# A change to a kernel

A Trainium2 kernel in raw Bass. Each change is traced through the code before it is run; then its result is given, and at the end why.

## The inputs

The reference program's inputs, by name, type and shape:

~~~text
x: float32 [8192, 64]
adj: int32 [8192, 8192]
L0_gnn_entity_embs: float32 [8192, 64]
L0_gnn_W: float32 [64, 64]
L0_gnn_a: float32 [128, 1]
L1_gnn_W: float32 [2, 64, 64]
L1_gnn_lin_w: float32 [2, 128, 32]
L1_gnn_lin_b: float32 [2, 32]
L1_gnn_attn: float32 [2, 32, 1]
L1_gnn_mlp_w: float32 [192, 64]
L1_gnn_mlp_b: float32 [64]
~~~

## The kernel

This version passes the check below. Parts that the changes do not touch are left out, as marked.

~~~python
from contextlib import ExitStack
import concourse.bass as bass
from concourse import mybir
ALU = mybir.AluOpType
ACT = mybir.ActivationFunctionType
F32 = mybir.dt.float32
BF16 = mybir.dt.bfloat16
FP8 = mybir.dt.float8e4
I32 = mybir.dt.int32
U8 = mybir.dt.uint8
ONE8 = 56
AX = mybir.AxisListType.X
P = 128
N = 8192
C = 64
HID = 32
CE = C + 1
NT = N // P
# ... lines 19 to 25 stand in the diff
NLAYER = 3
ALPHA = 0.2
# ... lines 28 to 54 stand in the diff
        at.setdefault(u * T_UNITS // UNITS, []).append(u)
    return at
UNIT_AT = unit_slots()
UNIT_AT_0 = {(u + 1) * T_UNITS // UNITS: [u] for u in range(UNITS)}
def build(nc, x, adj, ent, W0, a0, W12, lin_w, lin_b, attn, mlp_w, mlp_b, out):
    with ExitStack() as ctx:
        def sb(name, shape, dt=F32):
            return ctx.enter_context(nc.sbuf_tensor(name, shape, dt))
        def ps(name, shape, dt=F32):
            return ctx.enter_context(nc.psum_tensor(name, shape, dt))
        def sem(name):
            return ctx.enter_context(nc.semaphore(name))
        mask_d = nc.dram_tensor("mask_d", [NB, CH, P, RT * CW], U8).ap()
        uv_d = nc.dram_tensor("uv_d", [NLAYER, 2, N], F32).ap()
        xy_d = nc.dram_tensor("xy_d", [2, N, 2 * C], F32).ap()
        mask = sb("mask", [P, 2, CH, RT, CW], U8)
# ... lines 71 to 78 stand in the diff
        z = sb("z", [P, RT, C])
# ... lines 80 to 90 stand in the diff
        pw = sb("pw", [P, RT, CH])
        w4 = sb("w4", [P, RT])
        ns = sb("ns", [P, RT])
        nm = sb("nm", [P, RT])
# ... lines 95 to 97 left out
        mrow = sb("mrow", [3, 2, BI], BF16)
        rden = sb("rden", [P, RT])
        mom = sb("mom", [P, RT])
        mom2 = sb("mom2", [P, RT])
# ... lines 102 to 108 stand in the diff
        att = sb("att", [C, 2, HID])
        lbx = sb("lbx", [HID, 2, CE])
        attc = sb("attc", [HID, 2, 2])
        wld = xin[0:C, 0:NLAYER, 0:C]
        junk = sb("junk", [P, 2, CW], U8)
        ident = sb("ident", [P, P])
        identb = sb("identb", [P, P], BF16)
# ... lines 116 to 122 stand in the diff
        miscAb = miscA[:, :].bitcast(BF16)
        s_w = sem("weights_landed")
        s_zero = sem("memsets_done")
        s_const = sem("constants_done")
        s_wt = sem("w_turned")
# ... lines 128 to 138 stand in the diff
        s_fsum = sem("feature_sum_done")
        s_fsume = sem("feature_sum_out")
        s_start = sem("layer_start_done")
        s_stage = [sem(f"adjacency_landed{i}") for i in range(RT)]
        s_mask = sem("mask_unit_made")
        s_unit = sem("unit_minimum_done")
        s_mload = [sem(f"mask_loaded{i}") for i in range(2 * CH)]
# ... lines 146 to 154 stand in the diff
        s_startseq = sem("layer_start_steps")
        s_headseq = sem("head_steps")
        s_tailseq = [sem(f"tail_steps{l}") for l in range(NLAYER)]
# ... lines 158 to 163 stand in the diff
        s_ex = sem("tail_exp_done")
        s_mom = sem("variance_done")
# ... lines 166 to 169 left out
        s_om = sem("next_products")
        s_oe = sem("next_products_out")
# ... lines 172 to 174 left out
        s_rstd2 = sem("last_rstd_done")
        s_fin = sem("result_done")
# ... lines 177 to 184 stand in the diff
            body(2, 0, True, True)
            with eng.Fori(0, (NB - 4) // 2) as k:
                body(2 * k + 3, 1, True, True)
                body(2 * k + 4, 0, True, True)
            body(NB - 1, 1, False, True)
        adj_v = adj.rearrange("(b r p) (c w) -> b c r p w", r=RT, p=P, w=CW)
        x_v = x.rearrange("(b r p) c -> b p r c", r=RT, p=P)
        ent_v = ent.rearrange("(b r p) c -> b p r c", r=RT, p=P)
# ... lines 193 to 196 left out
        def _(sp):
            n_w = 0
            def w_load(dst, src):
                sp.dma_start(dst, src).then_inc(s_w, 16)
            sp.wait_ge(s_zero, 4)
            w_load(wld[:, 0, :], W0)
            w_load(wld[:, 1:3, :], W12.rearrange("l f g -> f l g"))
            w_load(wcat[0:C, 0:2, 0:C], W12.rearrange("l f g -> f l g"))
            w_load(wcat[0:C, :, C + 2:WC], mlp_w.rearrange("(l f) g -> f l g", l=NLAYER))
            w_load(wcat[C:CE, 0, C + 2:WC], mlp_b.rearrange("(o g) -> o g", o=1))
            with nc.allow_non_contiguous_dma(reason="a few hundred weights"):
# ... lines 208 to 210 left out
                for l in range(2):
                    w_load(att[:, l, :], attn[l].rearrange("h o -> o h").broadcast_to([C, HID]))
# ... lines 213 to 218 stand in the diff
            def xin_load(l, b):
                if l == 0:
                    sp.dma_start(xin[:, :, 0:C], x_v[b]).then_inc(s_xin, 16)
                else:
                    sp.dma_start(xin[:, :, :], xy_v[l - 1, b]).then_inc(s_xin, 16)
            def xin_free(l, b):
                if isinstance(b, int) and b == 0 and l != 1:
                    return
                if l < 2:
                    sp.wait_ge(s_x1, 16 * blk(l, b))
                else:
                    sp.wait_ge(s_mom2, b)
            def units(l, b, par):
                for u in range(UNITS):
                    c, r = divmod(u, RT)
                    if l == 0:
                        if not (isinstance(b, int) and b == 0 and c == 0):
                            sp.wait_ge(s_mask, blk(0, b) * UNITS + u - RT + 1)
                        sp.dma_start(stage[:, r, :], adj_v[b, c, r]).then_inc(s_stage[r], 16)
                        if r == RT - 1 and c > 0:
                            store(b, c - 1, par)
                    elif r == 0:
                        sp.dma_start(mask[:, par, c, :, :].rearrange("p r w -> p (r w)"),
# ... lines 242 to 244 left out
            def store(b, c, par):
                sp.wait_ge(s_mask, (b * CH + c + 1) * RT)
                sp.dma_start(mask_d[b, c], mask[:, par, c, :, :].rearrange("p r w -> p (r w)")).then_inc(
                    s_mst[par * CH + c], 16)
# ... lines 249 to 269 stand in the diff
                def body(b, par, head, tail):
                    if tail:
                        xin_free(l, b - 1)
# ... lines 273 to 290 stand in the diff
        def _(pool):
            for n, (m, v) in enumerate((
                    (wcat[:, :, :], 0.0), (wt[:, :, :], 0.0), (lbx[:, :, :], 0.0), (attc[:, :, :], 0.0),
                    (half[:, :], -0.5), (ones[:, :], 1.0), (ones3[:, :], 1.0), (ht[C:CE, :], 1.0),
                    (feat[:, :, :, C:CE], 1.0), (identb[:, :], 0.0), (nbig[:, :], 0.0), (ident[:, :], 0.0))):
                nc.gpsimd.memset(m, v).then_inc(s_zero, 1)
                pool.wait_ge(s_zero, n + 1)
# ... lines 298 to 314 stand in the diff
                    pool.wait_ge(s_mom2, b + 1)
                    nc.gpsimd.tensor_tensor(rstd[:, :], mom2[:, :], half[:, :], ALU.pow).then_inc(s_rstd2, 1)
                    pool.wait_ge(s_fin, b + 1)
                    nc.gpsimd.dma_start(out_v[b], pj[:, :, :]).then_inc(s_out, 16)
            for l in range(NLAYER):
                with pool.Fori(0, NB) as b:
                    tail(l, b)
        @block.scalar
        def _(act):
# ... lines 324 to 374 stand in the diff
                nc.scalar.activation(e[:, :, :], e[:, :, :], ACT.Exp).then_inc(s_ex, 1)
            def columns_out(l, b):
# ... lines 377 to 394 stand in the diff
                        elif not (isinstance(b, int) and b == 0 and l == 0):
                            act.wait_ge(s_y, blk(l, b))
# ... lines 397 to 407 stand in the diff
                if t == T_EXP:
                    tail_exp(l, b)
# ... lines 410 to 439 stand in the diff
            pe.wait_ge(s_const, 3)
            pe.wait_ge(s_w, 16 * 14)
            pe.wait_ge(s_setup, SEQ_SETUP)
            for l in range(NLAYER):
# ... lines 444 to 504 stand in the diff
                    for r in range(RT):
                        mm = nc.tensor.transpose(miscA[:, r * CE:(r + 1) * CE], acc_s[:, r * P:(r + 1) * P],
                                                 ident[0:CE, 0:CE])
                    mm.then_inc(s_gt, 1)
                if t == T_HT:
                    for r in range(RT):
# ... lines 511 to 517 stand in the diff
                                pe.wait_ge(s_oe, 4 * blk(l, b))
                        else:
                            pe.wait_ge(s_oe, 4 * blk(l, b) + 1)
                        for r in range(2):
                            mm = nc.tensor.matmul(miscB[:, r * WC:(r + 1) * WC],
# ... lines 523 to 537 stand in the diff
                    mm = nc.tensor.matmul(miscB[:, 0:CE], ones[:, :], feat[:, l % 2, j, :], start=(j == 0),
# ... lines 539 to 561 stand in the diff
        @block.vector
        def _(dve):
            dv = nc.vector
            def step(ins, seq, n):
                ins.then_inc(seq, 1)
                dve.wait_ge(seq, n)
            dve.wait_ge(s_w, 16 * 14)
            for l in range(2):
                for s in range(2):
# ... lines 571 to 582 stand in the diff
                if l > 0 and r == 0:
                    landed = 16 * ((b - par) // 2 + 1) if isinstance(b, int) else 8 * (b - par) + 16
                    dve.wait_ge(s_mload[par * CH + c], 16 * (l - 1) * (NB // 2) + landed)
                    dv.memset(st[:, 8 + c:9 + c], 0.0)
                dv.tensor_tensor_reduce(out=junk[:, u % 2, :], in0=mask[:, par, c, r, :], in1=vw[:, c * CW:(c + 1) * CW],
                                        scale=1.0, scalar=2.0, op0=ALU.add, op1=ALU.min,
                                        accum_out=pw[:, r, c:c + 1]).then_inc(s_unit, 1)
            def head(l, b, par):
                at = blk(l, b) * SEQ_HEAD
                dve.wait_ge(s_unit, (blk(l, b) + 1) * UNITS)
                step(dv.tensor_reduce(w4[:, :], pw[:, :, :], AX, ALU.min), s_headseq, at + 1)
                step(dv.tensor_scalar(emp[:, par, :], w4[:, :], 1.0, None, ALU.is_ge), s_headseq, at + 2)
                step(dv.scalar_tensor_tensor(ns[:, :], w4[:, :], st[:, 4:5], nuv[:, bass.ds(b * RT, RT)], ALU.mult,
# ... lines 596 to 602 stand in the diff
                step(dv.tensor_copy(parts[:, :, 0], nm[:, :]), s_headseq, at + 6)
                step(dv.tensor_tensor(r1[:, :], nm[:, :], parts[:, :, 0], ALU.subtract), s_headseq, at + 7)
                step(dv.tensor_copy(parts[:, :, 1], r1[:, :]), s_headseq, at + 8)
                step(dv.tensor_tensor(nm[:, :], r1[:, :], parts[:, :, 1], ALU.subtract), s_headseq, at + 9)
                dv.tensor_copy(parts[:, :, 2], nm[:, :]).then_inc(s_split, 1)
            def spread(a):
                return a.rearrange("p (r o) -> p r o", o=1).broadcast_to([P, RT, C])
            def row_sums_to_means(src, seq, at):
                step(dv.tensor_reduce(mom[:, :], src, AX, ALU.add), seq, at + 1)
                step(dv.tensor_scalar(mom[:, :], mom[:, :], 1.0 / C, None, ALU.mult), seq, at + 2)
            def variances(src):
                for r in range(RT):
                    ins = dv.tensor_tensor_reduce(out=z[:, r, :], in0=src[:, r, :], in1=src[:, r, :], scale=1.0 / C,
                                                  scalar=EPS, op0=ALU.mult, op1=ALU.add, accum_out=mom2[:, r:r + 1])
                return ins
            def tail_aggregate(l, b, par):
                seq, at = s_tailseq[l], b * SEQ_TAIL[l]
                dve.wait_ge(s_gt, blk(l, b) + 1)
                dve.wait_ge(s_fsume, l + 1)
                for r in range(RT):
                    ins = dv.scalar_tensor_tensor(g[:, r, :], fsum[:, :], emp[:, par, r:r + 1],
                                                  miscA[:, r * CE:(r + 1) * CE], ALU.mult, ALU.add)
                step(ins, seq, at + 1)
                step(dv.reciprocal(rden[:, :], g[:, :, C]), seq, at + 2)
                step(dv.tensor_tensor(z[:, :, :], g[:, :, 0:C], spread(rden[:, :]), ALU.mult), seq, at + 3)
                dve.wait_ge(s_xin, 16 * (blk(l, b) + 1))
                if l == 0:
                    step(dv.tensor_tensor(z[:, :, :], z[:, :, :], xin[:, :, 0:C], ALU.add), seq, at + 4)
                if not (l == 0 and isinstance(b, int) and b == 0):
                    dve.wait_ge(s_htt, blk(l, b))
                dv.tensor_scalar(hn[:, :, :], z[:, :, :], 0.0, -1.0, ALU.max, ALU.add)
                dv.tensor_scalar(e[:, :, :], z[:, :, :], 0.0, None, ALU.min).then_inc(s_ga, 1)
            def tail_features(l, b):
                seq, at = s_tailseq[l], b * SEQ_TAIL[l] + (4 if l == 0 else 3)
                dve.wait_ge(s_ex, blk(l, b) + 1)
                step(dv.tensor_tensor(hn[:, :, :], hn[:, :, :], e[:, :, :], ALU.add), seq, at + 1)
                if l == 0:
                    step(dv.tensor_tensor(hn[:, :, :], hn[:, :, :], xin[:, :, 0:C], ALU.add), seq, at + 2)
                    row_sums_to_means(hn[:, :, :], seq, at + 2)
                    step(dv.tensor_tensor(hn[:, :, :], hn[:, :, :], spread(mom[:, :]), ALU.subtract), seq, at + 5)
                    variances(hn).then_inc(s_mom, 1)
                else:
                    step(dv.tensor_scalar(z[:, :, :], xin[:, :, 0:C], ALPHA, None, ALU.mult), seq, at + 2)
                    dv.scalar_tensor_tensor(hn[:, :, :], hn[:, :, :], 1.0 - ALPHA, z[:, :, :], ALU.mult,
                                            ALU.add).then_inc(s_h, 1)
            def tail_norm(b):
                dve.wait_ge(s_rstd, b + 1)
                dv.tensor_tensor(hn[:, :, :], hn[:, :, :], spread(rstd[:, :]), ALU.mult).then_inc(s_h, 1)
            def tail_output(l, b):
                dve.wait_ge(s_oe, 4 * blk(l, b) + 2)
                yb = xin[:, :, C:2 * C]
                if l == 0:
                    dve.wait_ge(s_h, blk(l, b) + 1)
                    dv.tensor_copy(xin[:, :, 0:C], hn[:, :, :])
                    dv.tensor_tensor(yb, hn[:, :, :], pj[:, :, :], ALU.add).then_inc(s_y, 1)
                elif l == 1:
                    dv.tensor_tensor(yb, yb, pj[:, :, :], ALU.add).then_inc(s_y, 1)
                else:
                    seq, at = s_tailseq[l], b * SEQ_TAIL[l] + 5
                    step(dv.tensor_tensor(pj[:, :, :], yb, pj[:, :, :], ALU.add), seq, at + 1)
                    row_sums_to_means(pj[:, :, :], seq, at + 1)
                    step(dv.tensor_tensor(pj[:, :, :], pj[:, :, :], spread(mom[:, :]), ALU.subtract), seq, at + 4)
                    variances(pj).then_inc(s_mom2, 1)
            def tail_result(b):
                dve.wait_ge(s_rstd2, b + 1)
                dv.tensor_tensor(pj[:, :, :], pj[:, :, :], spread(rstd[:, :]), ALU.mult).then_inc(s_fin, 1)
            def tail_step(l, b, par, t):
                if t == T_A:
                    tail_aggregate(l, b, par)
                if t == T_B:
                    tail_features(l, b)
                if t == T_C and l == 0:
                    tail_norm(b)
                if t == T_Y:
# ... lines 677 to 689 stand in the diff
                dve.wait_ge(s_vb, 16 * (l + 1))
                step(dv.tensor_reduce(st[:, 0:1], vw[:, :], AX, ALU.max), s_startseq, at + 1)
                step(dv.tensor_reduce(st[:, 1:2], vw[:, :], AX, ALU.min), s_startseq, at + 2)
                step(dv.tensor_tensor(st[:, 2:3], st[:, 1:2], st[:, 0:1], ALU.subtract), s_startseq, at + 3)
                step(dv.tensor_scalar(st[:, 2:3], st[:, 2:3], 1.001, -1e-30, ALU.mult, ALU.add), s_startseq, at + 4)
                step(dv.reciprocal(st[:, 3:4], st[:, 2:3]), s_startseq, at + 5)
                step(dv.tensor_scalar(st[:, 4:5], st[:, 2:3], -1.0, None, ALU.mult), s_startseq, at + 6)
# ... lines 697 to 707 stand in the diff
                    if l * NB * UNITS + u > 1:
# ... lines 709 to 719 stand in the diff
                            if l == 0:
                                for u in range(UNITS + 1):
                                    if t == u * T_UNITS // UNITS:
# ... lines 723 to 726 left out
                                        else:
                                            dv.memset(st[:, 8:9], 0.0)
                                        if u > 0:
                                            unit_min(l, b + 1, 1 - par, u - 1)
                            else:
                                for u in UNIT_AT.get(t, []):
# ... lines 733 to 740 stand in the diff
def kernel(**inputs):
    import numpy as _np
# ... lines 743 to 755 left out
~~~

## The check

Each version is built for the chip and then run in the instruction-level simulator with its race detector on. The run must end, and the outputs must be finite and agree with the reference within bounds. A version can fail by a data race, a semaphore race, a deadlock, NaN or inf, wrong values, a read of memory that it has not written, or a refusal by the build. The simulator fills memory that was never written with NaN and refuses most reads of bytes that still belong to an earlier tile.

## Change 1, to the kernel above

~~~diff
--- before.py
+++ after.py
@@ -19,7 +19,6 @@
 BI = 512
 RT = BI // P
 NB = N // BI
-PAIRS = NT // 2
 CH = 4
 CW = N // CH
 UNITS = CH * RT
@@ -28,27 +27,32 @@
 BIG = 9.0e15
 EPS = 1e-5
 TS = 4
-ZS = 2
+ES = 4
+LAG = 2
+ON_ACT = (frozenset(j for j in range(NT) if j % 5 in (1, 3)), frozenset(), frozenset())
 WC = 2 * C + 2
 SEQ_SETUP = 4
-SEQ_START = 8
+SEQ_PREP = 4
+SEQ_START = 10
 SEQ_HEAD = 9
 SEQ_TAIL = (9, 5, 9)
-T_EVAC = 3
-T_TURN = 4
-T_A = 5
-T_EXP = 7
-T_B = 8
-T_C = 10
-T_HT = 12
-T_HTE = 13
-T_OUT = 14
-T_OUTE = 15
-T_Y = 17
-T_D = 19
-T_UNITS = 24
-T_HEAD = 25
-T_HEADT = 27
+T_EVAC = 6
+T_TURN = 8
+T_A = 10
+T_EXP = 14
+T_B = 17
+T_C = 20
+T_HT = 24
+T_HTE = 26
+T_OUT = 28
+T_OUTE = 30
+T_Y = 35
+T_D = 39
+T_UNITS = 48
+T_HEAD = 50
+T_HEADT = 53
+T_ROWS = 55
+T_UA = 58
 def unit_slots():
     at = {}
     for u in range(UNITS):
@@ -71,8 +75,10 @@
         stage = sb("stage", [P, RT, CW], I32)
         vw = sb("vw", [P, N])
         feat = sb("feat", [P, 2, NT, CE])
-        score = sb("score", [P, TS, 2, BI])
+        prob = sb("prob", [P, TS, BI])
         ub = sb("ub", [P, 2, BI])
+        cb = sb("cb", [P, 2, BI])
+        ua = sb("ua", [P, 2, BI])
         xin = sb("xin", [P, RT, 2 * C])
         acc_s = sb("acc_s", [CE, BI])
         g = sb("g", [P, RT, CE])
@@ -80,11 +86,13 @@
         e = sb("e", [P, RT, C])
         hn = sb("hn", [P, RT, C])
         ht = sb("ht", [CE, BI])
-        uvrow = sb("uvrow", [2, BI])
+        uvrow = sb("uvrow", [2 * RT, P])
+        uvrow0 = z[0:NT, :, :].rearrange("t r c -> t (r c)").rearrange("t (s p) -> t s p", s=2)
+        vu = sb("vu", [P, 2, RT])
         pj = sb("pj", [P, RT, C])
-        v8col = sb("v8col", [P, 2, NT])
-        v2col = sb("v2col", [P, 2, NT])
-        ucol = sb("ucol", [P, 2, NT])
+        v8col = sb("v8col", [P, NT])
+        v2col = sb("v2col", [P, NT])
+        vucol = sb("vucol", [P, 2, 2, NT])
         nuv = sb("nuv", [P, NT])
         st = sb("st", [P, 16])
         fsum = sb("fsum", [P, CE])
@@ -102,7 +110,8 @@
         half = sb("half", [P, RT])
         rstd = sb("rstd", [P, RT])
         wcat = sb("wcat", [CE, NLAYER, WC])
-        wuv0 = sb("wuv0", [CE, 2])
+        w0row = sb("w0row", [P, 2, C])
+        q0 = e[0:C, :, :].rearrange("f r c -> f (r c)").rearrange("f (s p) -> f s p", s=2)
         wt = sb("wt", [C, NLAYER, CE])
         q = sb("q", [C, NLAYER, 2])
         lin = sb("lin", [C, 2, 2, HID])
@@ -116,7 +125,7 @@
         nbig = sb("nbig", [P, P], BF16)
         ones = sb("ones", [P, P])
         ones3 = sb("ones3", [3, P], BF16)
-        zps = ps("zps", [P, ZS, 2, BI])
+        eps = ps("eps", [P, ES, BI])
         acc = ps("acc", [P, 2, BI])
         miscA = ps("miscA", [P, BI])
         miscB = ps("miscB", [P, BI])
@@ -128,11 +137,13 @@
         s_wte = sem("w_turned_out")
         s_wuv = sem("wuv_done")
         s_wcat = sem("wcat_done")
-        s_pin = [sem("prep_ent_landed"), sem("prep_x_landed")]
-        s_ptr = sem("prep_turned")
+        s_x0 = sem("x_landed")
+        s_q0 = sem("a_spread")
+        s_w0 = sem("w0row_done")
+        s_w0e = sem("w0row_out")
+        s_prep = sem("prep_steps")
+        s_pt = sem("prep_turned")
         s_pte = sem("prep_turned_out")
-        s_pmm = sem("prep_products")
-        s_pout = sem("prep_products_out")
         s_feat0 = sem("entity_features_landed")
         s_vb = sem("v_rows_landed")
         s_uvst = sem("uv_rows_stored")
@@ -146,9 +157,10 @@
         s_mst = [sem(f"mask_stored{i}") for i in range(2 * CH)]
         s_ub = [sem("ub_landed0"), sem("ub_landed1")]
         s_xin = sem("xin_landed")
-        s_z = sem("z_built")
-        s_lr = sem("leaky_done")
-        s_add = sem("scores_done")
+        s_prime = sem("banks_primed")
+        s_fill = sem("scores_started_by_dve")
+        s_filla = sem("scores_started_by_act")
+        s_z = sem("scores_masked")
         s_p = sem("probs_done")
         s_main = sem("probs_used")
         s_setup = sem("setup_steps")
@@ -158,6 +170,9 @@
         s_split = sem("maxima_split")
         s_mt = sem("maxima_turned")
         s_mte = sem("maxima_rows_out")
+        s_cb = sem("maxima_spread")
+        s_cbe = sem("maxima_spread_out")
+        s_ua = sem("ua_done")
         s_acce = sem("sums_out")
         s_gt = sem("sums_turned")
         s_ga = sem("tail_a_done")
@@ -177,8 +192,15 @@
         s_out = sem("result_stored")
         def blk(l, b):
             return l * NB + b
-        def pair(l, b, t):
-            return (l * NB + b) * PAIRS + t
+        def tile(l, b, j):
+            return (l * NB + b) * NT + j
+        def started(l, b, j, on_act):
+            def some(k, n):
+                return sum((i in ON_ACT[k]) == on_act for i in range(n))
+            return NB * sum(some(k, NT) for k in range(l)) + b * some(l, NT) + some(l, j + 1)
+        def ub_count(l, b, par):
+            in_layer = 16 * ((b - par) // 2 + 1) if isinstance(b, int) else 8 * (b - par) + 16
+            return 16 * l * (NB // 2) + in_layer
         def blocks(eng, body):
             body(0, 0, True, False)
             body(1, 1, True, True)
@@ -213,6 +235,7 @@
                     w_load(lbx[:, l, C:CE], lin_b[l].rearrange("(h o) -> h o", o=1))
                     w_load(attc[:, l, 1:2], attn[l])
             sp.dma_start(feat[:, 0, :, 0:C], ent.rearrange("(t p) c -> p t c", p=P)).then_inc(s_feat0, 16)
+            sp.dma_start(feat[:, 1, :, 0:C], x.rearrange("(t p) c -> p t c", p=P)).then_inc(s_x0, 16)
             def ub_load(l, b, par):
                 sp.dma_start(ub[:, par, :], uv_d[l, 1:2, bass.ds(b * BI, BI)].broadcast_to([P, BI])).then_inc(
                     s_ub[par], 16)
@@ -249,21 +272,14 @@
             for l in range(NLAYER):
                 if l == 0:
                     units(0, 0, 0)
-                    def rows(b):
-                        for s, (dst, src) in enumerate(((g[:, :, 0:C], ent_v), (z[:, :, :], x_v))):
-                            sp.dma_start(dst, src[b]).then_inc(s_pin[s], 16)
-                    rows(0)
-                    with sp.Fori(1, NB) as b:
-                        sp.wait_ge(s_ptr, 2 * b)
-                        rows(b)
-                    sp.wait_ge(s_uvst, 16 * 2 * NB)
+                    sp.wait_ge(s_uvst, 32)
                 else:
-                    sp.wait_ge(s_z, pair(l, 0, 0))
+                    sp.wait_ge(s_z, tile(l, 0, 0))
                     if l == 1:
                         for i in range(2 * CH):
                             sp.wait_ge(s_mst[i], 16 * NB // 2)
                     units(l, 0, 0)
-                    sp.wait_ge(s_uvst, 16 * (2 * NB + NB * l))
+                    sp.wait_ge(s_uvst, 32 * (1 + NB * l))
                     sp.wait_ge(s_x1, 16 * NB * l)
                 sp.dma_start(vw[:, :], uv_d[l, 0:1, :].broadcast_to([P, N])).then_inc(s_vb, 16)
                 ub_load(l, 0, 0)
@@ -273,18 +289,16 @@
                         xin_load(l, b - 1)
                     if head:
                         first = isinstance(b, int) and b == 0
-                        if l > 0 and not first:
-                            sp.wait_ge(s_z, pair(l, b, 0))
+                        if not (l == 0 and first):
+                            sp.wait_ge(s_z, tile(l, b, 0))
+                        ub_load(l, b + 1, 1 - par)
                         units(l, b + 1, 1 - par)
-                        if not (l == 0 and first):
-                            sp.wait_ge(s_lr, pair(l, b, 0))
-                        ub_load(l, b + 1, 1 - par)
                 blocks(sp, body)
                 xin_free(l, NB - 1)
                 xin_load(l, NB - 1)
             for i in range(2 * CH):
                 sp.wait_ge(s_mst[i], 16 * NB // 2)
-            sp.wait_ge(s_uvst, 16 * 4 * NB)
+            sp.wait_ge(s_uvst, 32 * (1 + 2 * NB))
             sp.wait_ge(s_x1, 16 * 2 * NB)
             sp.wait_ge(s_out, 16 * NB)
         @block.gpsimd
@@ -298,17 +312,19 @@
             for m, v in ((ident, 1.0), (identb, 1.0), (nbig, -BIG)):
                 nc.gpsimd.affine_select(out=m[:, :], in_=m[:, :], compare_op=ALU.not_equal, fill=v, base=0,
                                         pattern=[[-1, P]], channel_multiplier=1).then_inc(s_const, 1)
-            with pool.Fori(0, NB) as b:
-                for s in range(2):
-                    pool.wait_ge(s_pout, 2 * b + s + 1)
-                    nc.gpsimd.dma_start(uv_d[0, s:s + 1, bass.ds(b * BI, BI)], score[0:1, 0, s, :]).then_inc(s_uvst, 16)
+            for s in range(2):
+                pool.wait_ge(s_pte, s + 1)
+                nc.gpsimd.dma_start(uv_d[0, s].rearrange("(t p) -> t p", p=P), uvrow0[:, s, :]).then_inc(s_uvst, 16)
             def tail(l, b):
                 if l == 0:
                     pool.wait_ge(s_mom, blk(l, b) + 1)
                     nc.gpsimd.tensor_tensor(rstd[:, :], mom2[:, :], half[:, :], ALU.pow).then_inc(s_rstd, 1)
                 if l < 2:
                     pool.wait_ge(s_oe, 4 * blk(l, b) + 4)
-                    nc.gpsimd.dma_start(uv_d[l + 1, :, bass.ds(b * BI, BI)], uvrow[:, :]).then_inc(s_uvst, 16)
+                    for s in range(2):
+                        nc.gpsimd.dma_start(
+                            uv_d[l + 1, s, bass.ds(b * BI, BI)].rearrange("(r p) -> r p", p=P),
+                            uvrow[s * RT:(s + 1) * RT, :]).then_inc(s_uvst, 16)
                     pool.wait_ge(s_y, blk(l, b) + 1)
                     nc.gpsimd.dma_start(xy_v[l, b], xin[:, :, :]).then_inc(s_x1, 16)
                 else:
@@ -324,51 +340,32 @@
             for l in range(NLAYER):
                 act.wait_ge(s_wt, l + 1)
                 nc.scalar.activation(wt[:, l, 0:C], miscA[0:C, 0:C], ACT.Copy).then_inc(s_wte, 1)
-            for l in range(NLAYER):
-                act.wait_ge(s_wuv, l + 1)
-                dst = wuv0[:, :] if l == 0 else wcat[:, l - 1, C:C + 2]
-                nc.scalar.activation(dst, miscA[0:CE, 0:2], ACT.Copy).then_inc(s_wcat, 1)
-            def first_scores(b):
-                for s in range(2):
-                    act.wait_ge(s_ptr, 2 * b + s + 1)
-                    nc.scalar.activation(ht[0:C, :], miscA[0:C, :], ACT.Copy).then_inc(s_pte, 1)
-                    act.wait_ge(s_pmm, 2 * b + s + 1)
-                    if s == 0:
-                        nc.scalar.activation(v8col[:, 0, bass.ds(b * RT, RT)], miscA[:, 0:RT], ACT.Copy,
-                                             scale=1.0 - ALPHA)
-                        nc.scalar.activation(v2col[:, 0, bass.ds(b * RT, RT)], miscA[:, 0:RT], ACT.Copy,
-                                             scale=ALPHA)
-                    else:
-                        nc.scalar.activation(ucol[:, 0, bass.ds(b * RT, RT)], miscA[:, 0:RT], ACT.Copy)
-                    if not (isinstance(b, int) and b == 0):
-                        act.wait_ge(s_uvst, 32 * b)
-                    nc.scalar.activation(score[0:1, 0, s, :], miscB[0:1, :], ACT.Copy).then_inc(s_pout, 1)
-            first_scores(0)
-            with act.Fori(1, NB) as b:
-                first_scores(b)
-            def leaky(l, b, t, par):
-                g_ = pair(l, b, t)
-                if not (l == 0 and isinstance(b, int) and b == 0 and t < TS):
-                    act.wait_ge(s_main, g_ - TS + 1)
-                if t == 0:
+            for l in range(1, NLAYER):
+                act.wait_ge(s_wuv, l)
+                nc.scalar.activation(wcat[:, l - 1, C:C + 2], miscA[0:CE, 0:2], ACT.Copy).then_inc(s_wcat, 1)
+            act.wait_ge(s_w0, 1)
+            nc.scalar.activation(w0row[:, :, :], miscB[:, 0:2 * C].rearrange("p (s c) -> p s c", s=2),
+                                 ACT.Copy).then_inc(s_w0e, 1)
+            for s in range(2):
+                act.wait_ge(s_pt, s + 1)
+                nc.scalar.activation(uvrow0[:, s, :], miscA[0:NT, s * P:(s + 1) * P], ACT.Copy).then_inc(s_pte, 1)
+            def start_scores(l, b, j, par):
+                if not (l == 0 and isinstance(b, int) and b == 0 and j < ES):
+                    act.wait_ge(s_p, tile(l, b, j) - ES + 1)
+                elif j == min(ON_ACT[l]):
+                    act.wait_ge(s_prime, 1)
+                if j == min(ON_ACT[l]):
                     act.wait_ge(s_ub[par], ub_count(l, b, par))
-                for jj in range(2):
-                    j = 2 * t + jj
-                    ins = nc.scalar.activation(score[:, t % TS, jj, :], ub[:, par, :], ACT.Relu,
-                                               bias=v8col[:, l % 2, j:j + 1], scale=1.0 - ALPHA)
-                ins.then_inc(s_lr, 1)
-            def ub_count(l, b, par):
-                return 16 * (l * (NB // 2)) + (16 * ((b - par) // 2 + 1) if isinstance(b, int) else
-                                               8 * (b - par) + 16)
-            def probs(l, b, t):
-                act.wait_ge(s_add, pair(l, b, t) + 1)
-                for jj in range(2):
-                    j = 2 * t + jj
-                    sc = score[:, t % TS, jj, :]
-                    ins = nc.scalar.activation(sc, sc, ACT.Exp, bias=v2col[:, l % 2, j:j + 1])
-                ins.then_inc(s_p, 1)
+                nc.scalar.activation(eps[:, j % ES, :], ub[:, par, :], ACT.Relu, bias=v8col[:, j:j + 1],
+                                     scale=1.0 - ALPHA).then_inc(s_filla, 1)
+            def probs(l, b, j):
+                if not (l == 0 and isinstance(b, int) and b == 0 and j < TS):
+                    act.wait_ge(s_main, tile(l, b, j) - TS + 1)
+                act.wait_ge(s_z, tile(l, b, j) + 1)
+                nc.scalar.activation(prob[:, j % TS, :], eps[:, j % ES, :], ACT.Exp,
+                                     bias=v2col[:, j:j + 1]).then_inc(s_p, 1)
             def sums_out(l, b, par):
-                act.wait_ge(s_main, pair(l, b, PAIRS))
+                act.wait_ge(s_main, tile(l, b, NT))
                 nc.scalar.activation(acc_s[:, :], acc[0:CE, par, :], ACT.Copy).then_inc(s_acce, 1)
             def tail_exp(l, b):
                 act.wait_ge(s_ga, blk(l, b) + 1)
@@ -377,18 +374,16 @@
                 act.wait_ge(s_htt, blk(l, b) + 1)
                 nc.scalar.activation(ht[0:C, :], miscA[0:C, :], ACT.Copy).then_inc(s_hte, 1)
             def products_out(l, b, i):
-                n = 4 * blk(l, b) + i + 1
-                act.wait_ge(s_om, n)
+                act.wait_ge(s_om, 4 * blk(l, b) + i + 1)
                 if i < 2:
                     v = miscB[:, 0:2 * WC].rearrange("p (r w) -> p r w", w=WC)
                     if l < 2:
                         d = (l + 1) % 2
                         nc.scalar.activation(feat[:, d, bass.ds(b * RT + 2 * i, 2), 0:C], v[:, :, 0:C], ACT.Copy)
-                        nc.scalar.activation(v8col[:, d, bass.ds(b * RT + 2 * i, 2)], v[:, :, C], ACT.Copy,
-                                             scale=1.0 - ALPHA)
-                        nc.scalar.activation(v2col[:, d, bass.ds(b * RT + 2 * i, 2)], v[:, :, C], ACT.Copy,
-                                             scale=ALPHA)
-                        nc.scalar.activation(ucol[:, d, bass.ds(b * RT + 2 * i, 2)], v[:, :, C + 1], ACT.Copy)
+                        nc.scalar.activation(vucol[:, d, :, bass.ds(b * RT + 2 * i, 2)].rearrange("p s r -> p r s"),
+                                             v[:, :, C:C + 2], ACT.Copy)
+                        nc.scalar.activation(vu[:, :, 2 * i:2 * i + 2].rearrange("p s r -> p r s"),
+                                             v[:, :, C:C + 2], ACT.Copy)
                     if i == 0:
                         if l == 2 and not (isinstance(b, int) and b == 0):
                             act.wait_ge(s_out, 16 * b)
@@ -397,11 +392,14 @@
                     nc.scalar.activation(pj[:, 2 * i:2 * i + 2, :], v[:, :, C + 2:WC], ACT.Copy).then_inc(
                         s_oe, 3 if l == 2 and i == 1 else 1)
                 elif l < 2:
-                    act.wait_ge(s_uvst, 16 * (2 * NB + blk(l, b)))
-                    nc.scalar.activation(uvrow[:, :], miscB[0:2, :], ACT.Copy).then_inc(s_oe, 2)
+                    act.wait_ge(s_uvst, 32 * (1 + blk(l, b)))
+                    nc.scalar.activation(uvrow[:, :], miscB[0:2 * RT, 0:P], ACT.Copy).then_inc(s_oe, 2)
             def maxima_out(l, b, par):
                 act.wait_ge(s_mt, blk(l, b) + 1)
                 nc.scalar.activation(mrow[:, par, :], miscAb[0:3, 0:BI], ACT.Copy).then_inc(s_mte, 1)
+            def rows_out(l, b, par):
+                act.wait_ge(s_cb, blk(l, b) + 1)
+                nc.scalar.activation(cb[:, par, :], miscA[:, :], ACT.Copy).then_inc(s_cbe, 1)
             def tail_step(l, b, par, t):
                 if t == T_EVAC:
                     sums_out(l, b, par)
@@ -410,30 +408,30 @@
                 if t == T_HTE:
                     columns_out(l, b)
                 for i in range(3 if l < 2 else 2):
-                    if t == T_OUTE + i:
+                    if t == T_OUTE + 2 * i:
                         products_out(l, b, i)
             for l in range(NLAYER):
                 act.wait_ge(s_fsum, l + 1)
                 nc.scalar.activation(fsum[:, :], miscB[:, 0:CE], ACT.Copy).then_inc(s_fsume, 1)
                 maxima_out(l, 0, 0)
-                leaky(l, 0, 0, 0)
+                rows_out(l, 0, 0)
                 def body(b, par, head, tail):
-                    for t in range(PAIRS):
+                    for t in range(NT):
+                        if t in ON_ACT[l]:
+                            start_scores(l, b, t, par)
                         if t > 0:
                             probs(l, b, t - 1)
                         elif tail:
-                            probs(l, b - 1, PAIRS - 1)
+                            probs(l, b - 1, NT - 1)
                         if tail:
                             tail_step(l, b - 1, 1 - par, t)
                         if head and t == T_HEADT:
                             maxima_out(l, b + 1, 1 - par)
-                        if t + 1 < PAIRS:
-                            leaky(l, b, t + 1, par)
-                        elif head:
-                            leaky(l, b + 1, 0, 1 - par)
+                        if head and t == T_ROWS:
+                            rows_out(l, b + 1, 1 - par)
                 blocks(act, body)
-                probs(l, NB - 1, PAIRS - 1)
-                for t in range(PAIRS):
+                probs(l, NB - 1, NT - 1)
+                for t in range(NT):
                     tail_step(l, NB - 1, 1, t)
         @block.tensor
         def _(pe):
@@ -444,61 +442,55 @@
                 if l:
                     pe.wait_ge(s_wte, l)
                 nc.tensor.transpose(miscA[0:C, 0:C], wld[:, l, :], ident[0:C, 0:C]).then_inc(s_wt, 1)
+            for i in range(ES):
+                for r in range(RT):
+                    mm = nc.tensor.matmul(eps[:, i, r * P:(r + 1) * P], identb[:, :], identb[:, :], start=(r == 0),
+                                          stop=(r == RT - 1), skip_group_check=True)
+            mm.then_inc(s_prime, 1)
             pe.wait_ge(s_wte, NLAYER)
-            for l in range(NLAYER):
-                if l:
-                    pe.wait_ge(s_wcat, l)
-                mm = nc.tensor.matmul(miscA[0:CE, 0:2], wt[:, l, :], q[:, l, :], start=True, stop=(l == 0))
-                if l:
-                    mm = nc.tensor.matmul(miscA[0:CE, 0:2], lbx[:, l - 1, :], attc[:, l - 1, :], start=False,
-                                          stop=True)
-                mm.then_inc(s_wuv, 1)
-            pe.wait_ge(s_wcat, NLAYER)
-            for b in range(NB):
-                for s in range(2):
-                    src = g if s == 0 else z
-                    if b or s:
-                        pe.wait_ge(s_pout, 2 * b + s)
-                    pe.wait_ge(s_pin[s], 16 * b + 16)
-                    for r in range(RT):
-                        mm = nc.tensor.transpose(miscA[0:C, r * P:(r + 1) * P], src[:, r, 0:C], ident[:, :])
-                    mm.then_inc(s_ptr, 1)
-                    pe.wait_ge(s_pte, 2 * b + s + 1)
-                    for r in range(RT):
-                        nc.tensor.matmul(miscA[:, r:r + 1], ht[:, r * P:(r + 1) * P], wuv0[:, s:s + 1],
-                                         start=True, stop=True)
-                    nc.tensor.matmul(miscB[0:1, :], wuv0[:, s:s + 1], ht[:, :], start=True,
-                                     stop=True).then_inc(s_pmm, 1)
-            def build_z(l, b, t, par):
-                g_ = pair(l, b, t)
-                if not (l == 0 and isinstance(b, int) and b == 0 and t < ZS):
-                    pe.wait_ge(s_add, g_ - ZS + 1)
-                if t == 0:
-                    pe.wait_ge(s_mte, blk(l, b) + 1)
-                for jj in range(2):
-                    j = 2 * t + jj
-                    zt = zps[:, t % ZS, jj, :]
-                    c, o = divmod(j * P, CW)
-                    nc.tensor.matmul(zt, ones3[:, :], mrow[:, par, :], start=True, stop=False)
-                    for r in range(RT):
-                        mm = nc.tensor.matmul(zt[:, r * P:(r + 1) * P], mask[:, par, c, r, o:o + P].bitcast(FP8), nbig[:, :],
-                                              start=False, stop=(r == RT - 1))
+            for l in range(1, NLAYER):
+                if l > 1:
+                    pe.wait_ge(s_wcat, l - 1)
+                nc.tensor.matmul(miscA[0:CE, 0:2], wt[:, l, :], q[:, l, :], start=True, stop=False)
+                nc.tensor.matmul(miscA[0:CE, 0:2], lbx[:, l - 1, :], attc[:, l - 1, :], start=False,
+                                 stop=True).then_inc(s_wuv, 1)
+            pe.wait_ge(s_q0, 1)
+            for s in range(2):
+                mm = nc.tensor.matmul(miscB[:, s * C:(s + 1) * C], q0[:, s, :], wt[:, 0, 0:C], start=True, stop=True)
+            mm.then_inc(s_w0, 1)
+            pe.wait_ge(s_wcat, 2)
+            for s in range(2):
+                pe.wait_ge(s_prep, SEQ_PREP)
+                nc.tensor.transpose(miscA[0:NT, s * P:(s + 1) * P], vucol[:, 0, s, :], ident[:, :]).then_inc(s_pt, 1)
+            def wait_started(l, b, j):
+                on_act = j in ON_ACT[l]
+                pe.wait_ge(s_filla if on_act else s_fill, started(l, b, j, on_act))
+            def mask_scores(l, b, j, par):
+                on_act = j in ON_ACT[l]
+                et = eps[:, j % ES, :]
+                c, o = divmod(j * P, CW)
+                if on_act:
+                    nc.tensor.matmul(et, ones3[:, :], mrow[:, par, :], start=False, stop=False,
+                                     skip_group_check=True)
+                for r in range(RT):
+                    mm = nc.tensor.matmul(et[:, r * P:(r + 1) * P], mask[:, par, c, r, o:o + P].bitcast(FP8),
+                                          nbig[:, :], start=False, stop=(r == RT - 1), skip_group_check=True)
                 mm.then_inc(s_z, 1)
-            def main(l, b, t, par):
-                pe.wait_ge(s_p, pair(l, b, t) + 1)
-                if t == 0:
+            def main(l, b, j, par):
+                pe.wait_ge(s_p, tile(l, b, j) + 1)
+                if j == 0:
                     if not (l == 0 and isinstance(b, int) and b < 2):
                         pe.wait_ge(s_acce, blk(l, b) - 1)
-                for jj in range(2):
-                    j = 2 * t + jj
-                    mm = nc.tensor.matmul(acc[0:CE, par, :], feat[:, l % 2, j, :], score[:, t % TS, jj, :],
-                                          start=(j == 0), stop=(j == NT - 1))
-                mm.then_inc(s_main, 1)
+                nc.tensor.matmul(acc[0:CE, par, :], feat[:, l % 2, j, :], prob[:, j % TS, :],
+                                 start=(j == 0), stop=(j == NT - 1)).then_inc(s_main, 1)
             def turn_maxima(l, b):
                 pe.wait_ge(s_split, blk(l, b) + 1)
                 for r in range(RT):
                     mm = nc.tensor.transpose(miscAb[0:3, r * P:(r + 1) * P], parts[:, r, 0:3], identb[:, :])
                 mm.then_inc(s_mt, 1)
+            def spread_maxima(l, b, par):
+                pe.wait_ge(s_mte, blk(l, b) + 1)
+                nc.tensor.matmul(miscA[:, :], ones3[:, :], mrow[:, par, :], start=True, stop=True).then_inc(s_cb, 1)
             def tail_step(l, b, t):
                 if t == T_TURN:
                     pe.wait_ge(s_acce, blk(l, b) + 1)
@@ -511,7 +503,7 @@
                         mm = nc.tensor.transpose(miscA[0:C, r * P:(r + 1) * P], hn[:, r, :], ident[:, :])
                     mm.then_inc(s_htt, 1)
                 for i in range(2):
-                    if t == T_OUT + i:
+                    if t == T_OUT + 2 * i:
                         if i == 0:
                             pe.wait_ge(s_hte, blk(l, b) + 1)
                             if not (l == 0 and isinstance(b, int) and b == 0):
@@ -523,15 +515,14 @@
                                                   ht[:, (2 * i + r) * P:(2 * i + r + 1) * P], wcat[:, l, :],
                                                   start=True, stop=True)
                         mm.then_inc(s_om, 3 if l == 2 and i == 1 else 1)
-                if t == T_OUT + 2 and l < 2:
+                if t == T_OUT + 4 and l < 2:
                     pe.wait_ge(s_oe, 4 * blk(l, b) + 2)
-                    if True:
-                        nc.tensor.matmul(miscB[0:2, :], wcat[:, l, C:C + 2], ht[:, :], start=True,
-                                         stop=True).then_inc(s_om, 2)
+                    nc.tensor.transpose(miscB[0:2 * RT, 0:P], vu[:, :, :].rearrange("p s r -> p (s r)"),
+                                        ident[:, :]).then_inc(s_om, 2)
             for l in range(NLAYER):
                 if l == 0:
                     pe.wait_ge(s_feat0, 16)
-                    pe.wait_ge(s_pout, 2 * NB)
+                    pe.wait_ge(s_w0e, 1)
                 else:
                     pe.wait_ge(s_oe, 4 * blk(l, 0))
                 for j in range(NT):
@@ -539,23 +530,27 @@
                                           stop=(j == NT - 1))
                 mm.then_inc(s_fsum, 1)
                 turn_maxima(l, 0)
+                spread_maxima(l, 0, 0)
                 def body(b, par, head, tail):
-                    for t in range(PAIRS):
+                    for t in range(NT):
                         if tail and t == T_HT:
                             pe.wait_ge(s_h, blk(l, b))
-                        build_z(l, b, t, par)
-                        if t >= 2:
-                            main(l, b, t - 2, par)
+                        wait_started(l, b, t)
+                        if t >= LAG:
+                            main(l, b, t - LAG, par)
                         elif tail:
-                            main(l, b - 1, PAIRS - 2 + t, 1 - par)
+                            main(l, b - 1, NT - LAG + t, 1 - par)
+                        mask_scores(l, b, t, par)
                         if tail:
                             tail_step(l, b - 1, t)
                         if head and t == T_HEADT:
                             turn_maxima(l, b + 1)
+                        if head and t == T_ROWS:
+                            spread_maxima(l, b + 1, 1 - par)
                 blocks(pe, body)
-                main(l, NB - 1, PAIRS - 2, 1)
-                main(l, NB - 1, PAIRS - 1, 1)
-                for t in range(PAIRS):
+                for t in range(NT - LAG, NT):
+                    main(l, NB - 1, t, 1)
+                for t in range(NT):
                     if t == T_HT:
                         pe.wait_ge(s_h, blk(l, NB))
                     tail_step(l, NB - 1, t)
@@ -571,12 +566,16 @@
                     dv.tensor_tensor_reduce(out=acc_s[0:C, (2 * l + s) * HID:(2 * l + s + 1) * HID], in0=lin[:, l, s, :], in1=att[:, l, :], scale=1.0,
                                             scalar=0.0, op0=ALU.mult, op1=ALU.add,
                                             accum_out=q[:, l + 1, 1 - s:2 - s]).then_inc(s_setup, 1)
+            dve.wait_ge(s_zero, 12)
+            for s in range(2):
+                ins = dv.tensor_scalar(q0[:, s, :], ones[0:C, :], q[:, 0, s:s + 1], None, ALU.mult)
+            ins.then_inc(s_q0, 1)
             def make_mask(b, par, u):
                 c, r = divmod(u, RT)
                 dve.wait_ge(s_stage[r], 16 * (b * CH + c + 1))
                 if not (isinstance(b, int) and b < 2) and r == 0:
                     dve.wait_ge(s_mst[par * CH + c], 8 * (b - par))
-                    dve.wait_ge(s_z, pair(0, b - 1, 0))
+                    dve.wait_ge(s_z, tile(0, b - 1, 0))
                 dv.tensor_scalar(mask[:, par, c, r, :], stage[:, r, :], 0, ONE8, ALU.is_le, ALU.mult).then_inc(s_mask, 1)
             def unit_min(l, b, par, u):
                 c, r = divmod(u, RT)
@@ -596,7 +595,7 @@
                                              ALU.add), s_headseq, at + 3)
                 step(dv.scalar_tensor_tensor(nm[:, :], ns[:, :], ALPHA, ns[:, :], ALU.mult, ALU.min),
                      s_headseq, at + 4)
-                step(dv.scalar_tensor_tensor(nm[:, :], ucol[:, l % 2, bass.ds(b * RT, RT)], ALPHA, nm[:, :],
+                step(dv.scalar_tensor_tensor(nm[:, :], vucol[:, l % 2, 1, bass.ds(b * RT, RT)], ALPHA, nm[:, :],
                                              ALU.mult, ALU.add), s_headseq, at + 5)
                 if not (l == 0 and isinstance(b, int) and b == 0):
                     dve.wait_ge(s_mt, blk(l, b))
@@ -677,13 +676,34 @@
                     tail_output(l, b)
                 if t == T_D and l == 2:
                     tail_result(b)
-            def add(l, b, t):
-                dve.wait_ge(s_z, pair(l, b, t) + 1)
-                dve.wait_ge(s_lr, pair(l, b, t) + 1)
-                sc = score[:, t % TS, :, :]
-                dv.tensor_tensor(sc, sc, zps[:, t % ZS, :, :], ALU.add).then_inc(s_add, 1)
+            def start_scores(l, b, j, par):
+                if not (l == 0 and isinstance(b, int) and b == 0 and j < ES):
+                    dve.wait_ge(s_p, tile(l, b, j) - ES + 1)
+                elif j == 0:
+                    dve.wait_ge(s_prime, 1)
+                dv.scalar_tensor_tensor(eps[:, j % ES, :], ua[:, par, :], v8col[:, j:j + 1], cb[:, par, :],
+                                        ALU.add, ALU.max).then_inc(s_fill, 1)
+            def add_u(l, b, par):
+                dve.wait_ge(s_cbe, blk(l, b) + 1)
+                dve.wait_ge(s_ub[par], ub_count(l, b, par))
+                dv.scalar_tensor_tensor(ua[:, par, :], ub[:, par, :], 1.0 - ALPHA, cb[:, par, :], ALU.mult,
+                                        ALU.add).then_inc(s_ua, 1)
             for l in range(NLAYER):
                 if l == 0:
+                    dve.wait_ge(s_w0e, 1)
+                    dve.wait_ge(s_feat0, 16)
+                    for s in range(2):
+                        if s == 1:
+                            dve.wait_ge(s_x0, 16)
+                        w = w0row[:, s, :].rearrange("p (o c) -> p o c", o=1).broadcast_to([P, NT // 4, C])
+                        for k in range(4):
+                            pr = vw[:, k * (NT // 4) * C:(k + 1) * (NT // 4) * C].rearrange(
+                                "p (t c) -> p t c", c=C)
+                            src = feat[:, s, k * (NT // 4):(k + 1) * (NT // 4), 0:C]
+                            ins = dv.tensor_tensor(pr, src, w, ALU.mult)
+                        step(ins, s_prep, 2 * s + 1)
+                        step(dv.tensor_reduce(vucol[:, 0, s, :], vw[:, 0:NT * C].rearrange("p (t c) -> p t c", c=C),
+                                              AX, ALU.add), s_prep, 2 * s + 2)
                     for u in range(UNITS):
                         make_mask(0, 0, u)
                 at = SEQ_START * l
@@ -697,11 +717,15 @@
                 step(dv.tensor_scalar(vw[:, :], vw[:, :], st[:, 0:1], st[:, 3:4], ALU.subtract, ALU.mult),
                      s_startseq, at + 7)
                 if l == 0:
-                    dve.wait_ge(s_pout, 2 * NB)
+                    dve.wait_ge(s_prep, SEQ_PREP)
                 else:
                     dve.wait_ge(s_oe, 4 * blk(l, 0))
-                step(dv.tensor_scalar(nuv[:, :], ucol[:, l % 2, :], st[:, 0:1], -1.0, ALU.add, ALU.mult),
+                step(dv.tensor_scalar(nuv[:, :], vucol[:, l % 2, 1, :], st[:, 0:1], -1.0, ALU.add, ALU.mult),
                      s_startseq, at + 8)
+                step(dv.tensor_scalar(v8col[:, :], vucol[:, l % 2, 0, :], 1.0 - ALPHA, None, ALU.mult),
+                     s_startseq, at + 9)
+                step(dv.tensor_scalar(v2col[:, :], vucol[:, l % 2, 0, :], ALPHA, None, ALU.mult),
+                     s_startseq, at + 10)
                 if l == 0:
                     dve.wait_ge(s_mask, UNITS)
                 for u in range(UNITS):
@@ -709,11 +733,15 @@
                         dve.wait_ge(s_unit, blk(l, 0) * UNITS + u - 1)
                     unit_min(l, 0, 0, u)
                 head(l, 0, 0)
+                add_u(l, 0, 0)
                 def body(b, par, head_, tail_):
-                    for t in range(PAIRS):
+                    for t in range(NT):
                         for u in (UNIT_AT_0 if l == 0 else UNIT_AT).get(t, []) if head_ else []:
                             dve.wait_ge(s_unit, blk(l, b + 1) * UNITS + u - 1)
-                        add(l, b, t)
+                        if t == 0:
+                            dve.wait_ge(s_ua, blk(l, b) + 1)
+                        if t not in ON_ACT[l]:
+                            start_scores(l, b, t, par)
                         if tail_:
                             tail_step(l, b - 1, 1 - par, t)
                         if head_:
@@ -733,8 +761,10 @@
                                     unit_min(l, b + 1, 1 - par, u)
                             if t == T_HEAD:
                                 head(l, b + 1, 1 - par)
+                            if t == T_UA:
+                                add_u(l, b + 1, 1 - par)
                 blocks(dve, body)
-                for t in range(PAIRS):
+                for t in range(NT):
                     tail_step(l, NB - 1, 1, t)
 _INS = ["x", "adj", "L0_gnn_entity_embs", "L0_gnn_W", "L0_gnn_a", "L1_gnn_W", "L1_gnn_lin_w", "L1_gnn_lin_b",
         "L1_gnn_attn", "L1_gnn_mlp_w", "L1_gnn_mlp_b"]
~~~

### Trace

1. The hunks, in order.
- Constants: `PAIRS` and `ZS` go. `ES = 4`, `LAG = 2`, `ON_ACT`, `SEQ_PREP = 4`, `SEQ_START = 10` arrive, and the T slots roughly double.
- Buffers: `prob`, `cb`, `ua`, `vu`, `vucol`, `w0row` are new. `uvrow0` aliases `z` and `q0` aliases `e`. PSUM `zps` becomes `eps`.
- Semaphores: `s_x0`, `s_q0`, `s_w0`, `s_w0e`, `s_prep`, `s_pt`, `s_prime`, `s_fill`, `s_filla`, `s_cb`, `s_cbe`, `s_ua`.
- SP: x goes to `feat[:, 1]`, the prep row loads go, and `ub_load` moves ahead of `units`.
- Pool: two `uv_d` stores for prep and two per tail.
- ACT: `start_scores`, per-tile `probs`, `rows_out`, prep evacuations of `miscB` and `miscA`.
- PE: priming of `eps`, `w0row` product, two transposes of `vucol` into `miscA`, `mask_scores`, `spread_maxima`, transpose of `vu`.
- DVE: `q0`, prep products, `start_scores`, `add_u`, column scaling.

2. Space. PSUM: `eps` takes 4 banks, `acc` 2, `miscA` and `miscB` one each, which makes 8. In SBUF, `score` at 16 KiB becomes `prob` 8, `cb` 4 and `ua` 4. `w0row` adds 512 bytes and `uvrow` shrinks from 2048 to 512. There is no growth.

3. Does accumulation onto values written by DVE or ACT work? The Trainium skill's PSUM page says only TensorE changes the written-bits, and a matmul without the first flag adds where they are set. Priming uses `start=(r == 0)`: r=0 clears the bank and sets columns 0..127, and r=1..3 set the remainder on all 128 partitions. Later writes to `eps` are all `start=False`, so the bits stay set. The first fills wait on `s_prime`: DVE at j=0, ACT at j=1. This closes.

4. Ring of `eps`, slot j%4. The fill of tile 4 waits `s_p >= 1`, so Exp of tile 0 has finished reading the bank. PE waits `started(...)`. For l=0, b=0, j=3 on ACT the count is 2 (tiles 1 and 3). For j=4 on DVE it is 3 (0, 2, 4). At b=1, j=0 DVE has 64-26+1 = 39, since j%5 in (1,3) below 64 gives 13+13 = 26. In layers 1 and 2 ACT starts none. Would `min(ON_ACT[l])` on an empty set fail? It is only called under `if t in ON_ACT[l]`, so it is never reached. Exp waits `s_z`, tile+1. Each bank passes fill, PE, Exp, fill in order.

5. Ring of `prob`. Exp of tile 4 waits `s_main >= 1`. PE at t runs main(t-2), which needs Exp t-2, and Exp t-2 needs mask t-2, issued earlier. ACT at t may wait for z(t-1), which PE reaches after main(t-3). There is no cycle. The last tiles 62 and 63 run at t=0 and 1 of the next body, or after `blocks`. `sums_out` at t=6 waits for tile 64 of the previous block, which is reached.

6. Tail chain. PE turns at 8, DVE works at 10, ACT Exp at 14, DVE at 17 and 20, PE at 24, ACT at 26, PE at 28, ACT at 30. PE at 30 waits `s_oe` +1, given by ACT at 30 after `probs(29)`, which needs z29. PE at 32 waits +2 from ACT at 32, which needs z31. The heads run at 50, 53, 55, 58: `s_split`, `s_mt`, `s_mte`, `s_cb`, `s_cbe`. Each waiter follows its producer, so no deadlock appears.

7. `ub`, `cb`, `ua`. `ub_load(b+1)` overwrites the half of b-1 after `s_z >= tile(l,b,0)`, meaning every tile of b-1 is masked, hence filled by ACT or DVE. `add_u(b-1)` precedes those fills too. `rows_out(b+1)` writes `cb[1-par]` after PE passed tile 55 of b, so DVE's reads for b-1 are complete. Algebra: max(ua + v8, cb) equals cb + relu(0.8u + v8), matching the ACT form with `mrow` added by PE. Values agree.

8. Single-buffered `v8col` and `v2col`. DVE rewrites them after `s_oe >= 4*blk(l,0)`, which ACT reaches in the last tail, after its final Exp. They close. `vu` is overwritten a block later, and `s_oe` of the earlier transpose precedes that on ACT. `uvrow` waits `s_uvst >= 32*(1+blk)`, the full total of both DMAs per block.

9. Aliases. `q0` in `e` is read by PE before `s_w0`, and `e` is next written in a tail. `uvrow0` in `z` is read by pool DMAs. `z` is next written after `s_vb`, which SP issues after `s_uvst >= 32`. `vw` as scratch is read by DVE before `s_prep` 4, and its load follows the same `s_uvst`. `s_x0` and `s_feat0` guard the feature reads.

10. `miscB` in prep: `w0row` products increment `s_w0`, ACT evacuates, and the feature sum waits `s_w0e`. It closes.

11. `miscA` in prep. The wuv products are closed by `s_wcat >= 1` and then `>= 2`. The next users are:
`for s in range(2): pe.wait_ge(s_prep, SEQ_PREP)` and then `nc.tensor.transpose(miscA[0:NT, s * P:(s + 1) * P], ...).then_inc(s_pt, 1)`.
ACT runs `act.wait_ge(s_pt, s + 1)` and reads `miscA[0:NT, s * P:(s + 1) * P]`. Is anything between PE's s=1 write and ACT's s=0 read? With s=0 PE writes partitions 0..63, bytes 0..511, and `s_pt` becomes 1. ACT may now read those bytes. PE's wait for s=1 is again `s_prep >= 4`, already met, so it writes partitions 0..63, bytes 512..1023, at once. The two ranges are disjoint bytes but one 2 KiB bank and the same two quadrants.

12. Does another wait order them? `s_pte` is read only by pool (`pool.wait_ge(s_pte, s + 1)`) and by no PE line here. `s_wcat`, `s_prep` and `s_q0` are all satisfied before s=0. ACT's wait for s=0 is `s_pt >= 1`, not 2. Neither direction is ordered. The PSUM page of the Trainium skill says a TensorE write and a ScalarE read of one bank and quadrant at once collide, disjoint columns included, and that guarding must be by bank and quadrant.

13. Contrast within other users: the weight transposes have `pe.wait_ge(s_wte, l)`, and `T_OUT + 2` waits `s_oe` +1 before writing `miscB` again. `turn_maxima` on `miscA` follows `s_split`, which descends from `s_vb`, `s_uvst` and `s_pte` 2. `spread_maxima` waits `s_mte`. The T_TURN write waits `s_acce`, which ACT gives after `rows_out`. Only the prep pair is open.

14. Weighing. The rings, counts, written-bits and lifetimes hold. The one fault is in the preamble: the second `vucol` transpose against ACT's evacuation of the first, in bank `miscA`. The data would be right if the accesses missed each other in time, so what fails is the ordering check and not the values. The second transpose is issued directly behind the first, so it could finish before ACT actually touches the bank; that leaves some chance of a pass if only real overlap is flagged. The forecast is a PSUM bank conflict between PE and ACT.

Verdict before the run: it fails with a data race (chance of passing: 23 in 100).

### Result

The version failed with a data race.

~~~text
PsumBankConflict: PSUM bank conflict (core 0): Activation READ(miscA) and the earlier PE WRITE(miscA) both use PSUM bank 6, partitions 0-31, and nothing orders them: the earlier instruction is PE instruction #27 and engine Activation is only synchronized with PE instructions through #26.
Prior Instruction I-6249 :  PE Matmult wait:S[prep_steps]>=4 out=[dt.float32@miscA_set+128:[[512, 64], [1, 128]]] in=[dt.float32@ident_set:[[128, 128], [1, 128]], dt.float32@vucol_set+64:[[256, 128], [1, 64]]] start_tensor_calc=True stop_tensor_calc=True is_transpose=True tile_size=(128, 64) tile_position=(0, 0)  update:S[prep_turned]++1
Current Instruction I-994 : ACT Activation wait:S[prep_turned]>=1 out=[dt.float32@z_set:[[256, 64], [1, 128]]] in=[dt.float32@miscA_set:[[512, 64], [1, 128]], 0, 1, 0] func=ActivationFunctionType.Copy  update:S[prep_turned_out]++1
~~~

## Trying a fix

Steps 11 and 12 found this: PE #27, at `miscA_set+128`, is the `s = 1` transpose, while Activation, waiting `prep_turned>=1`, is synchronized only through #26 in bank 6. PE must wait for the first evacuation's `s_pte`; its data path stays unchanged.

~~~diff
--- before.py
+++ after.py
@@ -462,4 +462,6 @@
             for s in range(2):
                 pe.wait_ge(s_prep, SEQ_PREP)
+                if s:
+                    pe.wait_ge(s_pte, s)
                 nc.tensor.transpose(miscA[0:NT, s * P:(s + 1) * P], vucol[:, 0, s, :], ident[:, :]).then_inc(s_pt, 1)
             def wait_started(l, b, j):
~~~

The second transpose now follows the first ACT read, and the second ACT read already follows that transpose through `s_pt >= 2`. ACT can supply `s_pte = 1` with only `s_pt = 1`, so there is no cycle, and its second increment is ordered after the counted one. No buffer or total changes. The remaining risk is a later fault in the rings or tails that the early stop hid; their printed waits appear closed. Chance of passing: 85 in 100.

The patched version passed the check.

The run confirms that the patch clears the reported conflict and that nothing behind it fails the check; the patched version was not run on a chip. The patch cures the fault: `pe.wait_ge(s_pte, s)` puts the second transpose after ACT's first copy. It gives up the overlap of those two. Holding both ACT copies until `s_pt >= 2` is another place to mend, not tried here.

## Why change 1 failed

The deciding rule is on the Trainium skill's PSUM page: different engines must be ordered per bank and quadrant, disjoint columns included. In the kernel before the change, `pe.wait_ge(s_pout, 2 * b + s)` kept PE off `miscA` until ACT had finished; that wait left with its block. By that page an actual overlap on a chip raises `PSUM_COLLISION` and can corrupt the read; whether these two would overlap in time on a chip was not tested.

The trace in hindsight. The forecast was right, and steps 11 and 12 decided it. The result settles the doubt in step 14 about "if only real overlap is flagged": the checker objects to missing order, as "nothing orders them" says. The patched version changes only the prep handshake and passes, which agrees with step 13 that this pair alone was open, and with steps 3 to 9 on the rings, counts and aliases, as far as a simulator pass can.

To carry over. When a change has one engine write two ranges of one PSUM bank that share a 32-partition quadrant and hands each to another engine with its own increment, check that the second write waits for the first read, or that the reader waits for both writes; disjoint bytes do not help.
